# One chunk's column one-hots per half built on ScalarE with Square and Relu, and table chunk 0 split by VectorE

A Trainium2 kernel in raw Bass, reviewed for correctness before it was run.

## The reference

~~~python
import numpy as np
import jax
import jax.numpy as jnp
def _softmax(x, axis=-1):
    return jax.nn.softmax(x, axis=axis)
def _gelu(x):
    return jax.nn.gelu(x, approximate=True)
def _silu(x):
    return jax.nn.silu(x)
def _sigmoid(x):
    return jax.nn.sigmoid(x)
def _layernorm(x, axis=-1, eps=1e-05):
    m = jnp.mean(x, axis=axis, keepdims=True)
    v = jnp.var(x, axis=axis, keepdims=True)
    return (x - m) / jnp.sqrt(v + eps)
def _scatter_add(tgt, idx, src, axis=0):
    return tgt.at[idx].add(src)
def _segment_sum(src, seg, n):
    return jax.ops.segment_sum(src, seg, n)
kernel_name = 'mk_rec_standalone_d1_rec_r8_12985b'
def setup_inputs(seed: int=0):
    np.random.seed(seed)
    _w = jnp.asarray
    def _rec_inputs():
        import jax
        import jax.numpy as jnp
        _rk = jax.random.key(seed)
        r_ids = jax.random.randint(jax.random.fold_in(_rk, 1), (512, 32, 20), 0, 12500, jnp.int32)
        r_lengths = jax.random.randint(jax.random.fold_in(_rk, 2), (512, 32), 0, 21, jnp.int32)
        return (r_ids, r_lengths)
    r_ids, r_lengths = _rec_inputs()
    def _L0_rec_setup():
        import jax, jax.numpy as jnp
        import numpy as np
        B, F, V, L, E = (512, 32, 12500, 20, 64)
        key = jax.random.key(seed)
        k1, k2, k3 = jax.random.split(key, 3)
        ids = jax.random.randint(k1, (B, F, L), 0, V, dtype=jnp.int64)
        lengths = jax.random.randint(k2, (B, F), 0, L + 1, dtype=jnp.int64)
        tables = jax.random.normal(k3, (F, V, E), dtype=jnp.float32) * 0.02
        return {'ids': ids, 'lengths': lengths, 'tables': tables}
    _L0_rec_all = _L0_rec_setup()
    _L0_rec_in = {k: v for k, v in _L0_rec_all.items() if k in ('tables',)}
    del _L0_rec_all
    return {'r_ids': r_ids, 'r_lengths': r_lengths, 'L0_rec_tables': _L0_rec_in['tables']}
def reference(r_ids, r_lengths, L0_rec_tables):
    import jax
    import jax.numpy as jnp
    def _L0_rec_ref(ids, lengths, tables):
        import jax, jax.numpy as jnp
        import numpy as np
        B, F, V, L, E = (512, 32, 12500, 20, 64)
        F_, V_, E_ = tables.shape
        Bq, _, L_ = ids.shape
        flat = tables.reshape(F_ * V_, E_)
        offs = jnp.arange(F_, dtype=ids.dtype)[None, :, None] * V_
        emb = flat[ids + offs]
        mask = (jnp.arange(L_) < lengths[..., None]).astype(emb.dtype)
        pooled = jnp.einsum('bfle,bfl->bfe', emb, mask)
        out = pooled.reshape(Bq, F_ * E_)
        return jnp.nan_to_num(out)
    y = _L0_rec_ref(r_ids, r_lengths, L0_rec_tables)
    return y
_drawn_inputs = setup_inputs
def setup_inputs(seed=0):
    import zlib
    import numpy as np
    out = dict(_drawn_inputs(seed))
    spreads = {}
    factors = {}
    for name, (base, spread) in spreads.items():
        noise = np.random.default_rng([zlib.crc32(name.encode()), seed]).standard_normal(out[name].shape)
        drawn = base * np.exp(spread * noise) if base else spread * noise
        out[name] = jnp.asarray(drawn.astype(out[name].dtype))
    for name, factor in factors.items():
        out[name] = (out[name] * factor).astype(out[name].dtype)
    return out
~~~

## The kernel before

This version passed the check below.

Parts that the change does not touch are left out, as marked.

~~~python
from contextlib import ExitStack
import concourse.bass as bass
from concourse import mybir
P = 128
M = 19
TRIO = 3
GROUP = 2 * TRIO
SETS = 2
PARTS = 3
CHUNKS = 7
PER_CHUNK = 6
PAIRS = PER_CHUNK // 2
AHEAD = 2
BUFFERS = 8
SLOTS = BUFFERS // 2
PUT_AT = 2
def turn(l):
    return l % 2
PARTED_AT = {0: 9, 2: 16, 5: 28}
HIGH_AT = {0: 7, 1: 12, 2: 19, 3: 22, 4: 24, 5: 25, 6: 34}
PARTED_BY_VECTOR = {5: 1, 7: 3, 9: 4, 11: 6}
MIDDLE_AT = {1: 14, 3: 20, 4: 26, 6: 32}
FIRST_GATHER = 45
PAIR_OF_TILES = 27
PER_BODY = 109
def add_stage(t):
    return 41 + 13 * t // 3
def since(l):
    return 6 * l // 5
READ_FIRST, READ_SECOND, CLEAN = 1, CHUNKS + 1, CHUNKS + 3
SKIP = 1 << 22
DMA_SCRATCH = 15 * 1024
FMAX = 3.4028234663852886e38
MAGIC = 12582912.0
BYTE_UNIT = 2.0 ** -6
UPPER = 256.0
ALU = mybir.AluOpType
ACT = mybir.ActivationFunctionType
F32 = mybir.dt.float32
F16 = mybir.dt.float16
# ... lines 41 to 45 left out
AX_X = mybir.AxisListType.X
def geometry(B, V):
    J = -(-V // P)
    HALF = B // 2
    return J, HALF, 1 + CHUNKS * PER_CHUNK
def build_embedding_bag(nc, ids, lengths, tables, lookup_ids, lookup_lengths, lookup_place, ramps, triangle,
                        out_counted, out_gathered):
    B, F, L = ids.shape
    _, V, E = tables.shape
    J, HALF, GROUPS = geometry(B, V)
    G = F - M
    BLOCKS = B // P
    TILES = BLOCKS * G
    RANKS = TILES * P
    RECORD = L + 1
    WIDE = J * TRIO
    ROOM = -(-WIDE // 4) * 4
    JC = J // CHUNKS
    CE = JC * E
    HALVES = M * 2
    N = HALVES * GROUPS
    P_COLUMNS = GROUPS + 1
    LAST = GROUPS - 1
    EVICTIONS = 1 + CHUNKS * PAIRS
    LAST_BAGS = HALF - LAST * GROUP
    LAST_WORDS = LAST_BAGS // 2
    BODIES = -(-TILES // BUFFERS)
    COLUMNS = BODIES * BUFFERS
    LAST_BODY = TILES - (BODIES - 1) * BUFFERS
    STAGES = 2 * CHUNKS
    assert LAST_BODY in (SLOTS, BUFFERS) and BUFFERS % 2 == 0 and BODIES > 1
    assert sorted(HIGH_AT) == sorted(HIGH_AT, key=HIGH_AT.get) == list(range(CHUNKS))
    assert J % CHUNKS == 0 and GROUPS * GROUP >= HALF and PER_CHUNK % 2 == 0 and CHUNKS * PER_CHUNK == LAST
    assert STAGES % AHEAD == 0 and P_COLUMNS % 2 == 0 and L < 32 and LAST_BAGS == 4 and 2 * EVICTIONS % SETS == 0
    assert L % 4 == 0 and TRIO * L <= 64 and WIDE <= 512 and HALF == 2 * P and 2 * PARTS * E <= 512
    assert (M - 1) * V + J * P <= F * V and F * V + SKIP < 1 << 24
    table_rows = tables.rearrange("f v e -> (f v) e")
    sorted_records = nc.dram_tensor("sorted_records", (RANKS, RECORD), I32, kind="Internal").ap()
    counted_bags = out_counted.rearrange("(h b) n -> h b n", h=2)
    counted_rows = counted_bags[:, 0:LAST * GROUP].rearrange("h (g x s) n -> g s h x n", x=2, s=TRIO)
    STORES = 2 * TRIO + LAST_WORDS
    added_at = {divmod(add_stage(t), STAGES): t for t in range(TILES)}
    assert add_stage(TILES - 1) < M * STAGES
    LEFT = TILES
    with ExitStack() as ctx:
        def sb(name, shape, dt):
            return ctx.enter_context(nc.sbuf_tensor(name, shape, dt))
        def psum(name, shape, dt):
            return ctx.enter_context(nc.psum_tensor(name, shape, dt))
        def sem(name):
            return ctx.enter_context(nc.semaphore(name))
        count_words = [sb(f"counts{h}", [P, J * HALF // 4], I32) for h in range(2)]
        words = [w[:].bitcast(I16).rearrange("p (j w) -> p j w", w=HALF // 2) for w in count_words]
        counts = [w[:].bitcast(F8).rearrange("p (j w x) -> p j w x", w=HALF // 2, x=2) for w in count_words]
        table = sb("table", [P, J * E], F32)
        parts = sb("parts", [P, J, PARTS, E], BF16)
        remains = sb("remains", [P, 2, CE], F32)
        onehot_p = sb("onehot_p", [P, AHEAD, PAIRS + 1, P, 2], BF16)
        onehot_j = sb("onehot_j", [P, AHEAD, PER_CHUNK + 1, ROOM], BF16)
        ramp = sb("ramp", [P, 2 * P + ROOM], F16)
        place = sb("place", [P, 2], F32)
        worth = sb("worth", [P, 2], F16)
        back_a_slot = sb("back_a_slot", [P, 1], F32)
        lane = sb("lane", [P, 1], I32)
        minus_eye = sb("minus_eye", [P, P], BF16)
        p_of = sb("p_of", [P, HALVES, P_COLUMNS], F16)
        j_of = sb("j_of", [P, N], F16)
        pooled = sb("pooled", [P, BLOCKS * E], F32)
        pooled_rows = pooled[:].rearrange("p (h x e) -> p h x e", h=2, x=2)
        row_now = sb("row_now", [P, BUFFERS, RECORD], I32)
        rows = sb("rows", [P, BUFFERS, L * E], F32)
        zeros = sb("zeros", [P, L * E], F32)
        records = sb("records", [P, TILES, RECORD], I32)
        gathered = sb("gathered", [P, BUFFERS * E], F32)
        place_now = sb("place_now", [P, BUFFERS], I32)
        rank = sb("rank", [P, TILES], I32)
        depth = sb("depth", [P, COLUMNS], I32)
        later = sb("later", [P, COLUMNS], I32)
        arrival = sb("arrival", [P, 2, COLUMNS], I32)
        is_nan = sb("is_nan", [P, max(BLOCKS, SLOTS) * E], U8)
        FIRST_HALVES = slice(0, 2)
        OTHER_HALVES = slice(2, HALVES)
        def columns(halves):
            return slice(halves.start * GROUPS, halves.stop * GROUPS)
        lookups = rows[:].rearrange("p s n -> p (s n)")
        look_id, look_len = (lookups[:, k * N:(k + 1) * N].bitcast(I32) for k in range(2))
# ... lines 132 to 134 left out
        def piece(n, dt=I32):
            at[0] += n
            v = scratch[:, at[0] - n:at[0]]
            return v if dt == I32 else v.bitcast(dt)
        id_tile = piece(TILES * L).rearrange("p (k n) -> p k n", k=BLOCKS)
        len_tile = piece(TILES)
# ... lines 141 to 145 left out
        length = piece(TILES, F32)
        has_room = piece(max((L + 1) * TILES, L * COLUMNS), F32)
        has = has_room[:, 0:(L + 1) * TILES]
        until = piece((L + 1) * TILES, F32)
# ... lines 150 to 154 left out
        turn_f, arrival_f = (until[:, 2 * x * COLUMNS:2 * (x + 1) * COLUMNS].rearrange("p (x t) -> p x t", x=2)
                             for x in range(2))
        halves = piece(P + L + 1).bitcast(F16)
        tri, has_sum, before_h = halves[:, 0:2 * P], halves[:, 2 * P:2 * P + L + 1], halves[:, 2 * P + L + 1:2 * (P + L + 1)]
        pairs = [psum(f"pairs{s}", [P, 2, 512], F32) for s in range(SETS)]
        rest = psum("rest", [P, 2, 512], F32)
# ... lines 161 to 166 left out
        triangle_in = sem("triangle_in")
        iotas_done = sem("iotas_done")
        prepared = sem("prepared")
        zeros_ready = sem("zeros_ready")
        table_in = [sem(f"table_in{c}") for c in range(CHUNKS)]
        rest_done = sem("rest_done")
        cut_middle_saved = sem("cut_middle_saved")
        high_saved = sem("high_saved")
        eye_ready = sem("eye_ready")
        rest_begun = sem("rest_begun")
        chunk_copied = sem("chunk_copied")
        rest_ready = sem("rest_ready")
        middle_ready = sem("middle_ready")
        low_ready = sem("low_ready")
        low_saved = sem("low_saved")
        parts_ready = sem("parts_ready")
        table_used = sem("table_used")
        onehots_ready = sem("onehots_ready")
        counted = sem("counted")
        counts_saved = sem("counts_saved")
        products_begun = sem("products_begun")
        sums_done = sem("sums_done")
        sums_read = sem("sums_read")
        pooled_scaled = sem("pooled_scaled")
        clean_step = sem("clean_step")
        pooled_ready = sem("pooled_ready")
        pooled_stored = sem("pooled_stored")
        lengths_in = sem("lengths_in")
        length_counts = sem("length_counts")
        ranked = sem("ranked")
        records_ready = sem("records_ready")
        records_out = sem("records_out")
        first_records_in = sem("first_records_in")
        depths_ready = sem("depths_ready")
        scanned = sem("scanned")
        buffer_ready = [sem(f"buffer_ready{k}") for k in range(BUFFERS)]
        rows_in = [[sem(f"rows_in{k}_{x}") for x in range(2)] for k in range(BUFFERS)]
        fill_begun = sem("fill_begun")
        halved = sem("halved")
        added = sem("added")
        gathered_ready = sem("gathered_ready")
        gathered_stored = [sem(f"gathered_stored{x}") for x in range(2)]
        def group(f, h, c, i):
            return f * (2 * GROUPS) + c * PER_CHUNK + (h * GROUPS + i + 1)
        def eviction(f, h, c, q):
            return f * (2 * EVICTIONS) + c * PAIRS + (h * EVICTIONS + q + 1)
        def eviction_at(stage, q):
            return eviction(stage // STAGES, stage // CHUNKS % 2, stage % CHUNKS, q)
        def slot(h, c, q):
            return (h * CHUNKS + c) * PAIRS + q
        by_vector = sorted(PARTED_BY_VECTOR.values())
        begun_in = {u: c for c, u in PARTED_AT.items()}
        high_in = {u: c for c, u in HIGH_AT.items()}
        middle_in = {u: c for c, u in MIDDLE_AT.items()}
        PARTED = len(PARTED_AT)
        def parted(f, c):
            return f * PARTED + sorted(PARTED_AT).index(c) + 1
        def whole(c):
            return table[:, c * CE:(c + 1) * CE]
        def both_halves(c):
            return whole(c).rearrange("p (x j e) -> p x j e", x=2, e=E)
        def rest_halves():
# ... lines 229 to 240 left out
        def lookup_group(c, i):
            return LAST if i < 0 else c * PER_CHUNK + i
        def onehot_set(h, c, i):
            return h % AHEAD if i < 0 else (h * CHUNKS + c) % AHEAD
        def buffer_p(i):
            return (0, 0) if i < 0 else (1 + i // 2, i % 2)
        def pair(h, c, q):
            return pairs[(h * EVICTIONS + c * PAIRS + q + 1) % SETS]
        def sorted_tile(t):
            return TILES - 1 - t // 2 if t % 2 == 0 else t // 2
        def column(t):
            return t % BUFFERS * BODIES + t // BUFFERS
# ... lines 253 to 256 left out
        def _(sp):
# ... lines 258 to 260 left out
            sp.dma_start(look_len[:, first], lookup_lengths[:, first]).then_inc(first_lookups_in, 16)
            sp.dma_start(ramp[:, 0:2 * P + WIDE], ramps).then_inc(ramps_in, 16)
            def load(f, c):
                src = table_rows[f * V:f * V + J * P, :].rearrange("(p j) e -> p (j e)", j=J)
                sp.dma_start(whole(c), src[:, c * CE:(c + 1) * CE]).then_inc(table_in[c], 16)
            def reload(f, c):
                if c < CHUNKS - 1:
                    sp.wait_ge(table_used, (f - 1) * (CHUNKS - 1) + c + 1)
                else:
                    sp.wait_ge(sums_done, 2 * f)
                load(f, c)
            def store(f):
                sp.wait_ge(pooled_ready, f + 1)
                for s in range(TRIO):
                    for h in range(2):
                        sp.dma_start(counted_rows[:, s, h, :, f * E:(f + 1) * E],
                                     pooled_rows[s:LAST * TRIO:TRIO, h]).then_inc(pooled_stored, 16)
                for w, there in enumerate((slice(LAST * GROUP, HALF, 3), slice(LAST * GROUP + 1, HALF - 1))):
                    sp.dma_start(counted_bags[:, there, f * E:(f + 1) * E],
                                 pooled_rows[LAST * TRIO + w:LAST * TRIO + w + 1]).then_inc(pooled_stored, 16)
# ... lines 281 to 313 left out
        def _(pool):
# ... lines 315 to 327 left out
            for k in range(BLOCKS):
                pool.wait_ge(records_ready, k + 1)
                for t in range(k * G, (k + 1) * G):
                    nc.gpsimd.indirect_dma_start(
                        out=sorted_records, out_offset=bass.IndirectOffsetOnAxis(ap=rank[:, t:t + 1], axis=0),
                        in_=records[:, t, :], in_offset=None).then_inc(records_out, 16)
            pool.wait_ge(records_out, 16 * TILES)
            for t in range(BUFFERS):
# ... lines 336 to 339 left out
            def gather(b, k):
                pool.wait_ge(buffer_ready[k], b * 32 + 16)
                pool.sem_inc(fill_begun, 1)
                n = pool.value_load(depth[0:1, bass.ds(b + column(k), 1)], min_val=2, max_val=L)
                start = b * PER_BODY + (FIRST_GATHER + PAIR_OF_TILES * (k // 2))
                if k % 2:
                    start = start + pool.value_load(later[0:1, bass.ds(b + column(k), 1)], min_val=0, max_val=PAIR_OF_TILES)
                with ExitStack() as deeper:
                    for l in range(L):
                        if l > 1:
                            deeper.enter_context(pool.If(n > l))
                        if l % 2 == 0:
                            pool.wait_ge(counted, start + since(l))
                            pool.sem_inc(fill_begun, 1)
                        nc.gpsimd.indirect_dma_start(
                            out=rows[:, k, l * E:(l + 1) * E], out_offset=None, in_=table_rows,
                            in_offset=bass.IndirectOffsetOnAxis(ap=row_now[:, k, l:l + 1], axis=0),
                            bounds_check=last_row, oob_is_err=False).then_inc(rows_in[k][turn(l)], 16)
            def put(b, x):
                pool.wait_ge(gathered_ready, b * 2 + (x + 1))
                pool.sem_inc(fill_begun, 1)
                for k in range(x * SLOTS, (x + 1) * SLOTS):
                    nc.gpsimd.indirect_dma_start(
                        out=out_gathered, out_offset=bass.IndirectOffsetOnAxis(ap=place_now[:, k:k + 1], axis=0),
                        in_=gathered[:, k * E:(k + 1) * E], in_offset=None).then_inc(gathered_stored[x], 16)
            def body(b, first, tiles=BUFFERS):
                for k in range(tiles):
# ... lines 367 to 380 left out
        def _(act):
            act.dma_start(len_tile.rearrange("p (k f) -> p k f", k=BLOCKS),
                          lengths[:, M:F].rearrange("(k p) f -> p k f", p=P)).then_inc(lengths_in, 16)
            act.dma_start(tri, triangle).then_inc(triangle_in, 16)
            act.dma_start(id_tile, ids[:, M:F, :].rearrange("(k p) f l -> p k (f l)", p=P)).then_inc(gather_ids_in, 16)
            def save_counts(f, h, c, q):
                act.wait_ge(counted, eviction(f, h, c, q) + 1)
                if q < 0:
                    dst = words[h][:, :, LAST * TRIO:LAST * TRIO + LAST_WORDS]
                    src = pair(h, c, q)[:, 0, 0:WIDE].rearrange("p (j b) -> p j b", b=TRIO)[:, :, 0:LAST_WORDS]
                else:
                    g = lookup_group(c, 2 * q)
                    dst = words[h][:, :, g * TRIO:(g + 2) * TRIO].rearrange("p j (t b) -> p j t b", t=2)
                    src = pair(h, c, q)[:, :, 0:WIDE].rearrange("p t (j b) -> p j t b", b=TRIO)
                nc.scalar.activation(dst, src, ACT.Copy).then_inc(counts_saved, 1)
            def copy_chunk(f, c):
                if f == 0 and c == min(PARTED_AT):
                    act.wait_ge(rest_begun, 1)
                elif parted(f, c) > 1:
                    act.wait_ge(low_saved, parted(f, c) - 1)
                act.wait_ge(table_in[c], f * 16 + 16)
                nc.scalar.activation(rest_halves(), both_halves(c), ACT.Copy).then_inc(chunk_copied, 1)
            def save_high(f, c):
                act.wait_ge(table_in[c], f * 16 + 16)
                uppers = whole(c).bitcast(I16).rearrange("p (j e y) -> p j e y", e=E, y=2)[:, :, :, 1]
                nc.scalar.activation(part_rows(0, c).bitcast(I16), uppers, ACT.Copy).then_inc(high_saved, 1)
            def save_middle(f, c):
                act.wait_ge(rest_ready, parted(f, c))
                nc.scalar.activation(part_halves(1, c), rest_halves(), ACT.Copy).then_inc(middle_ready, 1)
            def save_low(f, c):
                act.wait_ge(low_ready, parted(f, c))
                nc.scalar.activation(part_halves(2, c), rest_halves(), ACT.Copy).then_inc(low_saved, 1)
            def save_cut_middle(f, c):
                act.wait_ge(rest_done, f * len(by_vector) + by_vector.index(c) + 1)
                nc.scalar.activation(part_rows(1, c), remains_of(c), ACT.Copy).then_inc(cut_middle_saved, 1)
            for f in range(M):
                for h in range(2):
                    save_counts(f, h, 0, -1)
                    for c in range(CHUNKS):
                        for q in range(PAIRS):
                            save_counts(f, h, c, q)
                            u = slot(h, c, q)
                            if u - 2 in begun_in:
                                save_low(f, begun_in[u - 2])
                            if u - 1 in begun_in:
                                save_middle(f, begun_in[u - 1])
                            if u in begun_in:
                                copy_chunk(f, begun_in[u])
                            if u in high_in:
                                save_high(f, high_in[u])
                            if u in middle_in:
                                save_cut_middle(f, middle_in[u])
        @block.tensor
        def _(pe):
            def count(f, h, c, q):
                n = eviction(f, h, c, q)
                free = n - (SETS - 2 if h == 0 and c == 0 and q < 1 else SETS - 1)
                if not known(free, 1):
                    pe.wait_ge(counts_saved, free)
                for x in range(1 if q < 0 else 2):
                    i = -1 if q < 0 else 2 * q + x
                    pe.wait_ge(onehots_ready, group(f, h, c, i) + 1)
                    s = onehot_set(h, c, i)
                    k, side = buffer_p(i)
                    last = nc.tensor.matmul(pair(h, c, q)[:, x, 0:WIDE], onehot_p[:, s, k, :, side],
                                            onehot_j[:, s, i + 1, 0:WIDE], start=True, stop=True)
                last.then_inc(counted, 1)
            def multiply(h, j0, j1):
                for j in range(j0, j1):
                    for k in range(HALF // P):
                        last = nc.tensor.matmul(sums[h][:, k * PARTS * E:(k + 1) * PARTS * E],
                                                counts[h][:, j, :, k], parts[:, j].rearrange("p t e -> p (t e)"),
                                                start=(j == 0 and k == 0), stop=(j == J - 1), skip_group_check=True)
                if j1 == J:
                    last.then_inc(sums_done, 1)
                elif h == 1 and j1 % JC == 0:
                    last.then_inc(table_used, 1)
            def begin_rest():
                pe.wait_ge(eye_ready, 1)
                pe.wait_ge(ramps_in, 32)
                for x in range(2):
                    last = nc.tensor.matmul(rest[:, x, :], minus_eye[:], ramp[:, 0:512], start=True, stop=True)
                last.then_inc(rest_begun, 1)
            def take_away(part, c, done):
                for x in range(2):
                    taken = part_halves(1, c)[:, x] if part else upper_half(c, x)
                    last = nc.tensor.matmul(rest[:, x, 0:CE // 2], minus_eye[:], taken,
                                            start=False, stop=True, skip_group_check=True)
                last.then_inc(done, 1)
            def part_table(f, u):
                if u - 2 in begun_in:
                    pe.wait_ge(middle_ready, parted(f, begun_in[u - 2]))
                    take_away(1, begun_in[u - 2], low_ready)
                if u - 1 in begun_in:
                    pe.wait_ge(chunk_copied, parted(f, begun_in[u - 1]))
                    take_away(0, begun_in[u - 1], rest_ready)
            def phase(f, h, with_counts=True, with_products=True):
                if with_counts:
                    count(f, h, 0, -1)
                if with_products:
                    pe.wait_ge(counts_saved, eviction(f, h, 0, -1))
                    free = 2 * f + (h - 1)
                    if not known(free, 1):
                        pe.wait_ge(sums_read, free)
                    pe.sem_inc(products_begun, 1)
                for c in range(CHUNKS):
                    for q in range(PAIRS):
                        if with_counts:
                            count(f, h, c, q)
                        if with_products:
                            if h == 1 and q == 0:
                                pe.wait_ge(high_saved, f * CHUNKS + (c + 1))
                                if c in PARTED_AT:
                                    pe.wait_ge(low_saved, parted(f, c))
                                else:
                                    pe.wait_ge(parts_ready, f * (CHUNKS - PARTED) + by_vector.index(c) + 1)
                                pe.sem_inc(products_begun, 1)
                            multiply(1 - h, c * JC + q * JC // PAIRS, c * JC + (q + 1) * JC // PAIRS)
                        if with_counts:
                            part_table(f, slot(h, c, q))
            def rank_lengths():
                pe.wait_ge(triangle_in, 16)
                pe.wait_ge(length_counts, 1)
                nc.tensor.matmul(sums[0][:, 0:L + 1], tri[:, 0:P], has_sum, start=True, stop=False)
                nc.tensor.matmul(sums[0][:, 0:L + 1], tri[:, P:2 * P], before_h, start=False, stop=True)
# ... lines 506 to 509 left out
            phase(0, 1)
            with pe.Fori(1, M) as f:
                for h in range(2):
                    phase(f, h)
            phase(M, 0, with_counts=False)
        @block.vector
        def _(dve):
# ... lines 517 to 521 left out
            def rows_of_block(k):
                idx = records[:, k * G:(k + 1) * G, 0:L]
                lens = len_tile[:, k * G:(k + 1) * G].unsqueeze(2).to_broadcast([P, G, L])
                if k:
                    dve.wait_ge(records_ready, k)
                nc.vector.tensor_tensor(masked, position, lens, ALU.is_ge)
                step(nc.vector.tensor_tensor(idx, id_tile[:, k, :].rearrange("p (f l) -> p f l", l=L), first_row, ALU.add))
                nc.vector.scalar_tensor_tensor(out=idx, in0=masked, scalar=float(SKIP), in1=idx,
                                               op0=ALU.mult, op1=ALU.add).then_inc(records_ready, 1)
            def by_value(x):
                return x.rearrange("p (v t) -> p v t", t=TILES)
            def over_tiles(x):
                return x.unsqueeze(2).to_broadcast([P, L + 1, TILES])
            def count_lengths():
                step(nc.vector.tensor_scalar(length, len_tile, 0.0, float(L), ALU.max, ALU.min))
                step(nc.vector.tensor_tensor(by_value(has), length.unsqueeze(1).to_broadcast([P, L + 1, TILES]),
                                             over_tiles(value), ALU.is_equal))
                step(nc.vector.tensor_tensor_scan(until, has, has, 0.0, ALU.add, ALU.max))
                ends = by_value(until)[:, :, TILES - 1]
                nc.vector.memset(before[:, 0:1], 0.0)
# ... lines 542 to 544 left out
            def rank_bags():
# ... lines 546 to 549 left out
                step(nc.vector.tensor_tensor(by_value(until), by_value(until), over_tiles(shift), ALU.add))
                step(nc.vector.tensor_tensor(until, until, has, ALU.mult))
                step(nc.vector.tensor_reduce(out=rank_f, in_=until.rearrange("p (v t) -> p t v", t=TILES),
                                             axis=AX_X, op=ALU.add))
                nc.vector.tensor_copy(rank[:], rank_f)
            def find_depths():
                fits = has_room[:, 0:COLUMNS * L].rearrange("p (t l) -> p t l", l=L)
                step(nc.vector.tensor_tensor(fits, below[:, 1:L + 1].unsqueeze(1).to_broadcast([P, COLUMNS, L]),
                                             last_rank.unsqueeze(2).to_broadcast([P, COLUMNS, L]), ALU.is_le))
                step(nc.vector.tensor_reduce(out=depth_f, in_=fits, axis=AX_X, op=ALU.add))
                step(nc.vector.tensor_reduce(out=runs_f, in_=fits.rearrange("p t (q x) -> p t q x", x=4)[:, :, :, 1::2],
                                             axis=AX_X, op=ALU.add))
                step(nc.vector.tensor_reduce(out=turn_f[:, 1, :], in_=runs_f, axis=AX_X, op=ALU.add))
                step(nc.vector.tensor_scalar(depth_f, depth_f, 2.0, None, ALU.max))
                step(nc.vector.tensor_scalar(turn_f[:, 1, :], turn_f[:, 1, :], 1.0, None, ALU.max))
                nc.vector.tensor_scalar(later[:], depth_f, -1.2, PAIR_OF_TILES - 2.0, ALU.mult, ALU.add)
                step(nc.vector.tensor_copy(depth[:], depth_f))
                step(nc.vector.tensor_tensor(turn_f[:, 0, :], depth_f, turn_f[:, 1, :], ALU.subtract))
                for k in range(BUFFERS):
                    mine = slice(column(k), column(k) + BODIES)
                    for x in range(2):
                        nc.vector.tensor_tensor_scan(arrival_f[:, x, mine], turn_f[:, x, mine], turn_f[:, x, mine], 0.0,
                                                     ALU.add, ALU.max).then_inc(scanned, 1)
                dve.wait_ge(scanned, 2 * BUFFERS)
                step(nc.vector.tensor_scalar(arrival[:], arrival_f, 16.0, None, ALU.mult))
                dve.sem_inc(depths_ready, 1)
            def columns_of_lookups(halves):
                part = columns(halves)
                a, b = work_a[:, part], work_b[:, part]
                step(nc.vector.tensor_scalar(a, look_id[:, part], 1.0 / J, 0.5 / J - 0.5, ALU.mult, ALU.add))
                step(nc.vector.tensor_scalar(b, a, MAGIC, MAGIC, ALU.add, ALU.subtract))
                nc.vector.tensor_copy(p_of[:, halves, 0:GROUPS], b.rearrange("p (h g) -> p h g", g=GROUPS))
                step(nc.vector.scalar_tensor_tensor(out=a, in0=b, scalar=-float(J), in1=look_id[:, part],
                                                    op0=ALU.mult, op1=ALU.add))
                step(nc.vector.tensor_scalar(b, a, float(TRIO), place[:, 1:2], ALU.mult, ALU.add))
                step(nc.vector.scalar_tensor_tensor(out=j_of[:, part], in0=look_len[:, part], scalar=place[:, 0:1], in1=b,
                                                    op0=ALU.is_gt, op1=ALU.mult))
                last = j_of[:, part].rearrange("p (h g) -> p h g", g=GROUPS)[:, :, LAST]
                step(nc.vector.tensor_scalar(last, last, back_a_slot[:], None, ALU.add))
            def weigh_lookups():
                moved = 2 * L - 0.5
                nc.vector.tensor_scalar(worth[:, 0:1], lane[:], 63.5, UPPER - 1, ALU.is_gt, ALU.mult)
                nc.vector.tensor_scalar(worth[:, 1:2], lane[:], moved, UPPER - 1, ALU.is_gt, ALU.mult)
                step(nc.vector.tensor_scalar(back_a_slot[:], lane[:], moved, None, ALU.is_gt))
                nc.vector.scalar_tensor_tensor(out=back_a_slot[:], in0=lane[:], scalar=63.5, in1=back_a_slot[:],
                                               op0=ALU.is_gt, op1=ALU.subtract)
                step(nc.vector.tensor_scalar(worth[:], worth[:], 1.0, None, ALU.add))
            def negate_eye():
                dve.wait_ge(ramps_in, 32)
                nc.vector.tensor_scalar(minus_eye[:], ramp_twice[:, :, 0], lane[:], -1.0, ALU.is_equal,
                                        ALU.mult).then_inc(eye_ready, 1)
            def prepare(c):
                if c == 0:
                    rank_bags()
                    dve.wait_ge(gather_ids_in, 16)
                if c < BLOCKS:
                    rows_of_block(c)
                elif c == BLOCKS:
                    find_depths()
                elif c == BLOCKS + 1:
                    dve.wait_ge(other_lookups_in, 32)
                    columns_of_lookups(OTHER_HALVES)
                    dve.sem_inc(lookups_read, 1)
            ramp_twice = ramp[:, 0:2 * P].rearrange("p (n x) -> p n x", x=2)
            def single(f, h):
                if f:
                    dve.wait_ge(counted, eviction(f - 1, h, 0, -1) + 1)
                n = (2 * f + h) * GROUPS + LAST
                s = onehot_set(h, 0, -1)
                nc.vector.tensor_scalar(onehot_p[:, s, 0, :, 0], ramp_twice[:, :, 0], p_of[:, 2 * f + h, LAST:LAST + 1], None,
                                        ALU.is_equal)
                nc.vector.tensor_scalar(onehot_j[:, s, 0, :], ramp[:, 2 * P:], j_of[:, n:n + 1], worth[:, 1:2],
                                        ALU.is_equal, ALU.mult).then_inc(onehots_ready, 1)
            def onehots(f, h, c, i):
                n = (2 * f + h) * GROUPS + lookup_group(c, i)
                s = onehot_set(h, c, i)
                if i == 0:
                    stage = f * STAGES + h * CHUNKS + c
                    if stage >= AHEAD:
                        dve.wait_ge(counted, eviction_at(stage - AHEAD, PAIRS - 1) + 1)
                    of_chunk = p_of[:, 2 * f + h, c * PER_CHUNK:(c + 1) * PER_CHUNK].rearrange("p (k x) -> p k x", x=2)
                    nc.vector.tensor_tensor(onehot_p[:, s, 1:, :, :], ramp_twice.unsqueeze(1).to_broadcast([P, PAIRS, P, 2]),
                                            of_chunk.unsqueeze(2).to_broadcast([P, PAIRS, P, 2]), ALU.is_equal)
                nc.vector.tensor_scalar(onehot_j[:, s, i + 1, :], ramp[:, 2 * P:], j_of[:, n:n + 1], worth[:, 0:1],
                                        ALU.is_equal, ALU.mult).then_inc(onehots_ready, 1)
            def cut_rest(f, c):
                dve.wait_ge(table_in[c], f * 16 + 16)
                uppers = whole(c).bitcast(BF16).rearrange("p (j e y) -> p j e y", e=E, y=2)[:, :, :, 1]
                nc.vector.tensor_tensor(remains_of(c), table_rows_of(c), uppers, ALU.subtract).then_inc(rest_done, 1)
            def cut_low(f, c):
                dve.wait_ge(cut_middle_saved, f * len(by_vector) + by_vector.index(c) + 1)
                nc.vector.tensor_tensor(part_rows(2, c), remains_of(c), part_rows(1, c),
                                        ALU.subtract).then_inc(parts_ready, 1)
            cleaned = [0]
            def nan_to_num(x):
                w = x.shape[1]
                cleaned[0] += 2
                nc.vector.tensor_tensor(is_nan[:, 0:w], x, x, ALU.not_equal).then_inc(clean_step, 1)
                nc.vector.tensor_scalar(x, x, FMAX, -FMAX, ALU.min, ALU.max).then_inc(clean_step, 1)
                dve.wait_ge(clean_step, cleaned[0])
                return nc.vector.copy_predicated(x, is_nan[:, 0:w], zeros[:, 0:1].to_broadcast([P, w]))
            def read_sums(f, h):
                dve.wait_ge(sums_done, 2 * f + h + 1)
# ... lines 653 to 658 left out
            def clean_pooled(f):
                dve.wait_ge(sums_read, 2 * f + 3)
                nc.vector.tensor_scalar(pooled[:], pooled[:], 1.0 / BYTE_UNIT, None, ALU.mult).then_inc(pooled_scaled, 1)
                dve.wait_ge(pooled_scaled, f + 1)
                nan_to_num(pooled[:]).then_inc(pooled_ready, 1)
# ... lines 664 to 686 left out
            def chunk(f, h, c):
                stage = h * CHUNKS + c
                if c == 0:
                    single(f, h)
                for i in range(PER_CHUNK):
                    onehots(f, h, c, i)
                    if stage in PARTED_BY_VECTOR and i == 1:
                        cut_rest(f, PARTED_BY_VECTOR[stage])
                    if stage - 1 in PARTED_BY_VECTOR and i == 4:
                        cut_low(f, PARTED_BY_VECTOR[stage - 1])
                if f and stage == READ_FIRST:
                    read_sums(f - 1, 0)
# ... lines 699 to 702 left out
                if (f, stage) in added_at:
                    add_rows(added_at[f, stage])
            nc.vector.memset(ramp[:, 2 * P + WIDE:], 0.0)
            nc.vector.memset(zeros[:], 0.0).then_inc(zeros_ready, 1)
            dve.sem_inc(sums_read, 1)
# ... lines 708 to 725 left out
def kernel(r_ids, r_lengths, L0_rec_tables):
# ... lines 727 to 730 left out
    B, F, L = ids.shape
    _, V, E = tables.shape
    J, HALF, GROUPS = geometry(B, V)
    TILES = B // P * (F - M)
# ... lines 735 to 746 left out
    arrays = {
# ... lines 748 to 753 left out
        "ramps": np.tile(ramps, (P, 1)),
# ... lines 755 to 757 left out
    args = [nc.dram_tensor(n, a.shape, mybir.dt.from_np(a.dtype), kind="ExternalInput").ap()
            for n, a in arrays.items()]
    args.append(nc.dram_tensor("out_counted", (B, M * E), F32, kind="ExternalOutput").ap())
    args.append(nc.dram_tensor("out_gathered", (TILES * P, E), F32, kind="ExternalOutput").ap())
# ... lines 762 to 766 left out
~~~

## The change

The change rebalances VectorE and ScalarE. In each half, one chunk (`BY_SCALAR = 3, 6`) gets its six `onehot_j` rows from ScalarE: six Square activations compute `(ramp - j)^2` into `squares`. One Relu with scale `-w` and bias `w` then turns a zero into the weight and everything else into 0. In exchange, table chunk 0 leaves the PSUM splitting path and is cut on VectorE (`PARTED_BY_VECTOR` gains `4: 0`). The `onehots_ready` numbering shrinks to 38 increments per half, and `scalar_onehots` tells TensorE when the ScalarE rows are ready.

~~~diff
--- before.py
+++ after.py
@@ -15,12 +15,15 @@
 SLOTS = BUFFERS // 2
 PUT_AT = 2
 def turn(l):
     return l % 2
-PARTED_AT = {0: 9, 2: 16, 5: 28}
-HIGH_AT = {0: 7, 1: 12, 2: 19, 3: 22, 4: 24, 5: 25, 6: 34}
-PARTED_BY_VECTOR = {5: 1, 7: 3, 9: 4, 11: 6}
-MIDDLE_AT = {1: 14, 3: 20, 4: 26, 6: 32}
+PARTED_AT = {2: 16, 5: 28}
+HIGH_AT = {0: 9, 1: 12, 2: 19, 3: 22, 4: 24, 5: 25, 6: 34}
+PARTED_BY_VECTOR = {4: 0, 5: 1, 7: 3, 9: 4, 11: 6}
+MIDDLE_AT = {0: 11, 1: 14, 3: 20, 4: 26, 6: 32}
+BY_SCALAR = 3, 6
+SQUARES_AT = {1: (0, 1), 3: (2, 3), 5: (4, 5)}, {33: (0, 1), 35: (2, 3), 36: (4, 5)}
+ONEHOTS_AT = 7, 37
 FIRST_GATHER = 45
 PAIR_OF_TILES = 27
 PER_BODY = 109
 def add_stage(t):
@@ -104,8 +107,11 @@
         onehot_j = sb("onehot_j", [P, AHEAD, PER_CHUNK + 1, ROOM], BF16)
         ramp = sb("ramp", [P, 2 * P + ROOM], F16)
         place = sb("place", [P, 2], F32)
         worth = sb("worth", [P, 2], F16)
+        weights = sb("weights", [P, 2], F32)
+        minus_j = sb("minus_j", [P, HALVES, PER_CHUNK], F32)
+        squares = sb("squares", [P, PER_CHUNK, ROOM], BF16)
         back_a_slot = sb("back_a_slot", [P, 1], F32)
         lane = sb("lane", [P, 1], I32)
         minus_eye = sb("minus_eye", [P, P], BF16)
         p_of = sb("p_of", [P, HALVES, P_COLUMNS], F16)
@@ -181,8 +187,11 @@
         low_saved = sem("low_saved")
         parts_ready = sem("parts_ready")
         table_used = sem("table_used")
         onehots_ready = sem("onehots_ready")
+        minus_ready = sem("minus_ready")
+        scalar_onehots = sem("scalar_onehots")
+        count_begun = sem("count_begun")
         counted = sem("counted")
         counts_saved = sem("counts_saved")
         products_begun = sem("products_begun")
         sums_done = sem("sums_done")
@@ -205,10 +214,12 @@
         halved = sem("halved")
         added = sem("added")
         gathered_ready = sem("gathered_ready")
         gathered_stored = [sem(f"gathered_stored{x}") for x in range(2)]
+        IN_HALF = 1 + (CHUNKS - 1) * PER_CHUNK + 1
         def group(f, h, c, i):
-            return f * (2 * GROUPS) + c * PER_CHUNK + (h * GROUPS + i + 1)
+            made = 0 if i < 0 else 1 + sum(1 if x == BY_SCALAR[h] else PER_CHUNK for x in range(c))
+            return f * (2 * IN_HALF) + (h * IN_HALF + made + max(i, 0))
         def eviction(f, h, c, q):
             return f * (2 * EVICTIONS) + c * PAIRS + (h * EVICTIONS + q + 1)
         def eviction_at(stage, q):
             return eviction(stage // STAGES, stage // CHUNKS % 2, stage % CHUNKS, q)
@@ -412,9 +423,17 @@
                 nc.scalar.activation(part_halves(2, c), rest_halves(), ACT.Copy).then_inc(low_saved, 1)
             def save_cut_middle(f, c):
                 act.wait_ge(rest_done, f * len(by_vector) + by_vector.index(c) + 1)
                 nc.scalar.activation(part_rows(1, c), remains_of(c), ACT.Copy).then_inc(cut_middle_saved, 1)
+            def square(f, h, i):
+                nc.scalar.activation(squares[:, i, :], ramp[:, 2 * P:], ACT.Square, bias=minus_j[:, 2 * f + h, i:i + 1])
+            def scalar_chunk(f, h):
+                s = onehot_set(h, BY_SCALAR[h], 0)
+                nc.scalar.activation(onehot_j[:, s, 1:, :], squares[:], ACT.Relu, bias=weights[:, 0:1],
+                                     scale=weights[:, 1:2]).then_inc(scalar_onehots, 1)
             for f in range(M):
+                if f < 2:
+                    act.wait_ge(minus_ready, 2 * f + 2)
                 for h in range(2):
                     save_counts(f, h, 0, -1)
                     for c in range(CHUNKS):
                         for q in range(PAIRS):
@@ -425,8 +444,12 @@
                             if u - 1 in begun_in:
                                 save_middle(f, begun_in[u - 1])
                             if u in begun_in:
                                 copy_chunk(f, begun_in[u])
+                            if u == ONEHOTS_AT[h]:
+                                scalar_chunk(f, h)
+                            for i in SQUARES_AT[h].get(u, ()):
+                                square(f, h, i)
                             if u in high_in:
                                 save_high(f, high_in[u])
                             if u in middle_in:
                                 save_cut_middle(f, middle_in[u])
@@ -438,9 +461,14 @@
                 if not known(free, 1):
                     pe.wait_ge(counts_saved, free)
                 for x in range(1 if q < 0 else 2):
                     i = -1 if q < 0 else 2 * q + x
-                    pe.wait_ge(onehots_ready, group(f, h, c, i) + 1)
+                    if i < 0 or c != BY_SCALAR[h]:
+                        pe.wait_ge(onehots_ready, group(f, h, c, i) + 1)
+                    elif i == 0:
+                        pe.wait_ge(onehots_ready, group(f, h, c, i) + 1)
+                        pe.wait_ge(scalar_onehots, f * 2 + (h + 1))
+                        pe.sem_inc(count_begun, 1)
                     s = onehot_set(h, c, i)
                     k, side = buffer_p(i)
                     last = nc.tensor.matmul(pair(h, c, q)[:, x, 0:WIDE], onehot_p[:, s, k, :, side],
                                             onehot_j[:, s, i + 1, 0:WIDE], start=True, stop=True)
@@ -585,16 +613,23 @@
                 step(nc.vector.scalar_tensor_tensor(out=j_of[:, part], in0=look_len[:, part], scalar=place[:, 0:1], in1=b,
                                                     op0=ALU.is_gt, op1=ALU.mult))
                 last = j_of[:, part].rearrange("p (h g) -> p h g", g=GROUPS)[:, :, LAST]
                 step(nc.vector.tensor_scalar(last, last, back_a_slot[:], None, ALU.add))
+                for h in range(2):
+                    c = BY_SCALAR[h]
+                    these = slice(halves.start + h, halves.stop, 2)
+                    of_half = j_of[:].rearrange("p (h g) -> p h g", g=GROUPS)[:, these, c * PER_CHUNK:(c + 1) * PER_CHUNK]
+                    nc.vector.tensor_scalar(minus_j[:, these, :], of_half, -1.0, None, ALU.mult).then_inc(minus_ready, 1)
             def weigh_lookups():
                 moved = 2 * L - 0.5
                 nc.vector.tensor_scalar(worth[:, 0:1], lane[:], 63.5, UPPER - 1, ALU.is_gt, ALU.mult)
                 nc.vector.tensor_scalar(worth[:, 1:2], lane[:], moved, UPPER - 1, ALU.is_gt, ALU.mult)
                 step(nc.vector.tensor_scalar(back_a_slot[:], lane[:], moved, None, ALU.is_gt))
                 nc.vector.scalar_tensor_tensor(out=back_a_slot[:], in0=lane[:], scalar=63.5, in1=back_a_slot[:],
                                                op0=ALU.is_gt, op1=ALU.subtract)
                 step(nc.vector.tensor_scalar(worth[:], worth[:], 1.0, None, ALU.add))
+                nc.vector.tensor_copy(weights[:, 0:1], worth[:, 0:1])
+                nc.vector.tensor_scalar(weights[:, 1:2], worth[:, 0:1], -1.0, None, ALU.mult)
             def negate_eye():
                 dve.wait_ge(ramps_in, 32)
                 nc.vector.tensor_scalar(minus_eye[:], ramp_twice[:, :, 0], lane[:], -1.0, ALU.is_equal,
                                         ALU.mult).then_inc(eye_ready, 1)
@@ -627,10 +662,15 @@
                     stage = f * STAGES + h * CHUNKS + c
                     if stage >= AHEAD:
                         dve.wait_ge(counted, eviction_at(stage - AHEAD, PAIRS - 1) + 1)
                     of_chunk = p_of[:, 2 * f + h, c * PER_CHUNK:(c + 1) * PER_CHUNK].rearrange("p (k x) -> p k x", x=2)
-                    nc.vector.tensor_tensor(onehot_p[:, s, 1:, :, :], ramp_twice.unsqueeze(1).to_broadcast([P, PAIRS, P, 2]),
-                                            of_chunk.unsqueeze(2).to_broadcast([P, PAIRS, P, 2]), ALU.is_equal)
+                    made = nc.vector.tensor_tensor(onehot_p[:, s, 1:, :, :],
+                                                   ramp_twice.unsqueeze(1).to_broadcast([P, PAIRS, P, 2]),
+                                                   of_chunk.unsqueeze(2).to_broadcast([P, PAIRS, P, 2]), ALU.is_equal)
+                    if c == BY_SCALAR[h]:
+                        made.then_inc(onehots_ready, 1)
+                if c == BY_SCALAR[h]:
+                    return
                 nc.vector.tensor_scalar(onehot_j[:, s, i + 1, :], ramp[:, 2 * P:], j_of[:, n:n + 1], worth[:, 0:1],
                                         ALU.is_equal, ALU.mult).then_inc(onehots_ready, 1)
             def cut_rest(f, c):
                 dve.wait_ge(table_in[c], f * 16 + 16)
~~~

## The check

The check is the build for the chip, then a run in the instruction-level simulator with its race detector on. The run must end, and the outputs must be finite and agree with the reference within bounds. The ways it can end:

A. it passes
B. a data race: two accesses to the same memory (SBUF, PSUM or DRAM) that nothing orders, a PSUM bank conflict among them
C. a semaphore race: a wait that different increments can meet, or an increment or clear that is not ordered with a wait and can change what the wait sees
D. deadlock or hang: instructions wait on each other for ever, whether the build finds the cycle, the simulator stops, or the run times out
E. NaN or inf turns up in an output or on the way
F. wrong values: finite, but they differ from the reference by more than the check allows
G. a read of memory that was never written or still holds another tile's data, or an access out of bounds
H. the build refuses the kernel: no space, an operand or instruction that the hardware rules do not allow, or a check of the builder such as low-precision accumulation
I. the chip stops the program with an error

## The review, before the run

**`squares` (written and read by ScalarE).** This is the riskiest place. `square` writes `squares[:, i, :]` with no `then_inc`, and `scalar_chunk` reads all of `squares[:]` with no wait of its own. Only waits that happen to lie between them could order the two.
- Half 0: rows 4 and 5 are written at u=5 and the Relu runs at u=7. At u=7 `save_counts` waits for `counted` at eviction n=8. TensorE had waited there for `counts_saved >= n - 1`, which guarantees saves only through u=5. The squares are issued after the u=5 save, so the guaranteed chain misses them by one.
- Half 1: rows 4 and 5 are written at u=36 and the Relu runs at u=37. The only ScalarE increment after those squares and before the Relu is the u=37 save itself. That save's wait comes before it, so no semaphore path can cover these rows.

The rest of the kernel does not leave a same-engine read-after-write bare. VectorE wraps such pairs in `step(...)`. `clean_pooled` waits on VectorE's own `sums_read` although many VectorE instructions lie between, and `nan_to_num` waits on `clean_step`. The Trainium skill's "VectorE: DVE Perf Modes" says issue order alone does not make a same-engine read-after-write safe, and gives a ScalarE case. It also says one intervening op removed the staleness measured on VectorE, so the save in between may hide the hazard on silicon. A detector that wants a completion edge will still report it.

**`onehot_j` reuse.** Safe. Both scalar chunks use set 1 (stages 3 and 13), last read at stages 1 and 11. ScalarE has passed `counted` for u=7 or u=37, in stages 2 and 12. VectorE's next write waits for the scalar stage's evictions. The `single` row 0 is disjoint from `1:`.

**`squares` reuse across halves.** Safe. The Relu's increment passes through TensorE and `counted` before the next Square.

**`onehots_ready`.** Each half gives 1 + 6·6 + 1 = 38 = `IN_HALF`. `group` gives `made + i`, and the scalar chunk's single increment matches its `i == 0` wait. Matmuls i=1..5 follow in TensorE order.

**`scalar_onehots`.** One per half against `f * 2 + (h + 1)`. The Relu at u=7 or 37 needs nothing from count u=9 or 39, so there is no cycle.

**`minus_ready`.** Two increments per `columns_of_lookups` call, against waits of 2 and 4. The slices cover indices 0, 1 and then 2..37 of `minus_j`. `weights` is written before these increments because `back_a_slot` comes from the same function. `ramp` is ordered by the `counted` wait at u=1.

**Chunk 0 on VectorE.** `by_vector` becomes [0,1,3,4,6], and `CHUNKS - PARTED` = 5 agrees with it. `MIDDLE_AT[0]` = 11 (stage 3) waits for a cut that VectorE makes at stage 4. That cut needs only the stage 2 counts and `table_in[0]`, the same lead as the other entries. If the hidden `remains_of` alternates by index, each buffer's reader finishes before its rewrite.

**Numerics.** d=0 gives w; |d|≥1 gives w − w·d² ≤ 0, hence 0. bf16 rounding keeps squares of nonzero integers at least 1, and weights 1 and 256 are exact.

**Space.** The new tensors add about 4.5 KB per partition. The visible tensors total about 196 KB (decimal) before them. The hidden size of `scratch` and `DMA_SCRATCH = 15 * 1024` leave some doubt about a tight fit.

Least trusted: the unguarded Square-to-Relu hand-over through `squares`.

A 0.24, B 0.55, C 0.02, D 0.03, E 0.01, F 0.03, G 0.01, H 0.10, I 0.01

Forecast: B

## The result

The version failed with a data race.

~~~text
RaceCondition: Single-core race (core 0)
READ(squares) without proper synchronization with prior op WRITE(squares) which is Activation instruction #15, but this READ is only synchronized with Activation instructions through #14.
Prior Instruction I-3820 : ACT Activation out=[dt.bfloat16@squares_set+1184:[[1776, 128], [1, 296]]] in=[dt.float16@ramp_set+256:[[552, 128], [1, 296]], dt.float32@minus_j_set+4:[[228, 128], [1, 1]], 1, 0] func=ActivationFunctionType.Square 
Current Instruction I-3826 : ACT Activation out=[dt.bfloat16@onehot_j_set+2368:[[4144, 128], [1, 1776]]] in=[dt.bfloat16@squares_set:[[1776, 128], [1, 1776]], dt.float32@weights_set:[[2, 128], [1, 1]], dt.float32@weights_set+1:[[2, 128], [1, 1]], 0] func=ActivationFunctionType.Relu  update:S[scalar_onehots]++1
~~~

## The repair

A later version passed the same check. Against the failing version:

~~~diff
--- before.py
+++ after.py
@@ -183,18 +183,19 @@
         chunk_copied = sem("chunk_copied")
         rest_ready = sem("rest_ready")
         middle_ready = sem("middle_ready")
         low_ready = sem("low_ready")
         low_saved = sem("low_saved")
         parts_ready = sem("parts_ready")
         table_used = sem("table_used")
         onehots_ready = sem("onehots_ready")
         minus_ready = sem("minus_ready")
+        squared = sem("squared")
         scalar_onehots = sem("scalar_onehots")
         count_begun = sem("count_begun")
         counted = sem("counted")
         counts_saved = sem("counts_saved")
         products_begun = sem("products_begun")
         sums_done = sem("sums_done")
         sums_read = sem("sums_read")
         pooled_scaled = sem("pooled_scaled")
         clean_step = sem("clean_step")
@@ -419,21 +420,24 @@
                 act.wait_ge(rest_ready, parted(f, c))
                 nc.scalar.activation(part_halves(1, c), rest_halves(), ACT.Copy).then_inc(middle_ready, 1)
             def save_low(f, c):
                 act.wait_ge(low_ready, parted(f, c))
                 nc.scalar.activation(part_halves(2, c), rest_halves(), ACT.Copy).then_inc(low_saved, 1)
             def save_cut_middle(f, c):
                 act.wait_ge(rest_done, f * len(by_vector) + by_vector.index(c) + 1)
                 nc.scalar.activation(part_rows(1, c), remains_of(c), ACT.Copy).then_inc(cut_middle_saved, 1)
             def square(f, h, i):
-                nc.scalar.activation(squares[:, i, :], ramp[:, 2 * P:], ACT.Square, bias=minus_j[:, 2 * f + h, i:i + 1])
+                made = nc.scalar.activation(squares[:, i, :], ramp[:, 2 * P:], ACT.Square, bias=minus_j[:, 2 * f + h, i:i + 1])
+                if i == PER_CHUNK - 1:
+                    made.then_inc(squared, 1)
             def scalar_chunk(f, h):
                 s = onehot_set(h, BY_SCALAR[h], 0)
+                act.wait_ge(squared, f * 2 + (h + 1))
                 nc.scalar.activation(onehot_j[:, s, 1:, :], squares[:], ACT.Relu, bias=weights[:, 0:1],
                                      scale=weights[:, 1:2]).then_inc(scalar_onehots, 1)
             for f in range(M):
                 if f < 2:
                     act.wait_ge(minus_ready, 2 * f + 2)
                 for h in range(2):
                     save_counts(f, h, 0, -1)
                     for c in range(CHUNKS):
                         for q in range(PAIRS):
~~~

## Which parts matter

Each of these was run through the same check:

- only the part of the repair at lines 192 to 192 (from `scalar_onehots = sem("scalar_onehots")`) of the failing version: failed with a data race, as before

## Why

**The fault.** ScalarE hands `squares` from six Square activations to one Relu, and nothing orders the last rows of that hand-over. `square` calls `nc.scalar.activation(squares[:, i, :], ...)` with no `then_inc`. `scalar_chunk` reads `squares[:]` with no wait. Both are on ScalarE, but the check does not accept program order on ScalarE as completion of the earlier write.

**Which instructions the message names.** `squares_set+1184` is 4 · 296, so the write is row 4. `minus_j_set+4` is half index 0, `i = 4`, so this is `f = 0`, `h = 0`. The Relu writes `onehot_j_set+2368` = 7 · 296 + 296, which is set 1, row 1. That is the set of chunk 3 in half 0.

**Why "only through #14".** In half 0 the rows are written after the saves at u = 1, 3 and 5, and the Relu follows the save at u = 7.
- The save at u = 7 is eviction 8 and waits for `counted` to reach 9.
- Before counting eviction 8, TensorE executes `pe.wait_ge(counts_saved, free)` with `free` = 8 − 1 = 7.
- The seventh save is the one at u = 5, so the Relu knows only that this save has finished.
- Rows 4 and 5 are issued just after that save.

Counting ScalarE's three `act.dma_start` calls first, the u = 5 save is instruction 14, row 4's Square is 15, row 5's is 16 and the Relu is 19. Counting the DMA starts is an inference, but it gives both printed numbers. Rows 0 to 3 come before instruction 14 and are covered by this chain.

**Half 1, by count (not run).** The schedule there is tighter. The save at u = 37 is eviction 39, and TensorE waited for 38 saves, which ends at u = 35. The Squares for rows 2 and 3 follow the u = 35 save and those for rows 4 and 5 follow the u = 36 save. Rows 2 to 5 are therefore uncovered. The run stopped at the half 0 report, so no message shows this.

**The repair.** Two statements do the work together:
- `made.then_inc(squared, 1)` on row 5, the last Square of each half.
- `act.wait_ge(squared, f * 2 + (h + 1))` before the Relu.

There is one increment per half and two per `f`, so the waits ask for 1, 2, 3 and so on. Each increment stands before its wait in ScalarE's own order, so the wait can always be met. The increment is only on row 5. Rows 0 to 4 are covered because they come earlier on the same engine, which agrees with the checker's wording "through #14".

This is a cure and not a silencing: the Relu now waits for the completion of the last write it reads, and no longer leans on the waits of the saves. It still relies on `SQUARES_AT` issuing row 5 last in each half and before the Relu.

The line `squared = sem("squared")` only declares the semaphore. Run alone it failed with a data race, as before. The increment without the wait, or the wait without the increment, was not run. By the code the first would order nothing, and the second would leave ScalarE waiting for ever.

The rest of the change is untouched by the repair and passes with it: the `group` numbering, `minus_ready`, `scalar_onehots`, the move of table chunk 0 to VectorE and the new tensors.

## On a chip

The evidence does not settle this. The Trainium skill's "VectorE: DVE Perf Modes" reports stale same-engine reads on trn2 without a semaphore, a ScalarE accumulator output read by the next operation among them, but says one intervening VectorE operation removed the staleness it measured. Here at least one save stands between the last Square and the Relu, so a chip might return the right values, while a stale row would put wrong weights into `onehot_j`.

## The review in hindsight

The review was right in both letter and place. The deciding step was to ask what the Relu's nearest earlier wait really proves: "TensorE had waited there for `counts_saved >= n - 1`, which guarantees saves only through u=5", followed by the finding that rows 4 and 5 are issued after that save. The tool's row 4 and "through #14" match that count.

One real flaw is in half 1, where the review lists only rows 4 and 5. The same count with u = 37 guarantees saves only through u = 35. `SQUARES_AT` issues rows 2 and 3 after that save, so they were uncovered too. Applying the half 0 formula to `35: (2, 3)` would have shown it.

## What to carry to other kernels

When work moves to an engine in several instructions that pass data to each other, give the hand-over its own semaphore, even though producer and consumer share the engine. Do not count on waits put there for other buffers: write down the last instruction such a wait proves finished, and compare it with the last write. With two PSUM sets (`SETS = 2`), the wait `counts_saved >= n - 1` leaves the newest instructions unproved. Here, declaring the semaphore changed nothing until the last write incremented it and the reader waited for it.
